# A change to a kernel

A Trainium2 kernel in Tile. Each change is traced through the code before it is run; then its result is given, and at the end why.

## The inputs

The reference program's inputs, by name, type and shape:

~~~text
x: float32 [64, 128, 128]
ctx_768: float32 [64, 77, 96]
L0_xattn_w_q: float32 [128, 1024]
L0_xattn_w_kv: float32 [96, 2048]
L0_xattn_w_out: float32 [1024, 128]
L0_xattn_b_out: float32 [128]
L0_ffn_router_w: float32 [8, 128]
L0_ffn_w1: float32 [8, 176, 128]
L0_ffn_w2: float32 [8, 128, 176]
L0_ffn_w3: float32 [8, 176, 128]
L0_ffn_sw1: float32 [176, 128]
L0_ffn_sw2: float32 [128, 176]
L0_ffn_sw3: float32 [176, 128]
~~~

## The kernel

This version passes the check below. Parts that the changes do not touch are left out, as marked.

~~~python
from contextlib import ExitStack
import concourse.bass as bass
import concourse.tile as tile
from concourse import mybir
from concourse._compat import with_exitstack
from concourse.masks import make_identity
F32 = mybir.dt.float32
BF16 = mybir.dt.bfloat16
I32 = mybir.dt.int32
AF = mybir.ActivationFunctionType
ALU = mybir.AluOpType
AX = mybir.AxisListType
B, NQ, D = 64, 128, 128
NKV, DC = 77, 96
KM, KS = 64, 16
KR = NKV - KM
KP = 2 * NKV
NH, HD = 16, 64
INNER = NH * HD
NT = 10
E, I = 8, 176
IR = I - 128
HI = 64 + IR
W1, W3, WR, W2F, W2R, WALL = 0, 128, 256, 256 + HI, 384 + HI, 512 + HI
G = 4
NG = B // G
SETS = (9, 5, 2)
KEPT = 7
QUAD = 4
def n_quads(n):
    return -(-(2 * n * G * NQ // 128 + E - 1) // QUAD)
T = G * NQ
EPS = 1e-5
AHEAD = 2
NAT = 2
NHR = 2
NX1 = 3
DW = D + 2
NOWHERE = -1.0
LEAST = 2.0**-126
SCALE = HD ** -0.5
# ... lines 42 to 59 left out
):
    nc = tc.nc
    PSUM = bass.MemoryType.PSUM
    const = ctx.enter_context(tc.tile_pool(name="const", bufs=1))
    grp = ctx.enter_context(tc.tile_pool(name="grp", bufs=2))
    dram = ctx.enter_context(tc.tile_pool(name="dram", bufs=1, space=bass.MemoryType.DRAM))
    small = ctx.enter_context(tc.tile_pool(name="small", bufs=3))
    ps_s = ctx.enter_context(tc.tile_pool(name="ps_s", bufs=1, space=PSUM))
    ps_g = ctx.enter_context(tc.tile_pool(name="ps_g", bufs=6, space=PSUM))
    bat = ctx.enter_context(tc.tile_pool(name="bat", bufs=2))
    ffn = ctx.enter_context(tc.tile_pool(name="ffn", bufs=2))
    per_set = ctx.enter_context(tc.tile_pool(name="per_set", bufs=2))
    def weights_of(engine, w, q, n, name):
        to = ffn.tile([128, WALL], F32, tag="w", name=f"{name}_{q}", bufs=2 * QUAD)
        to = to[:, : 4 * n].rearrange("p (m d) -> p m d", d=n)
        engine.dma_start(out=to, in_=w[:, 4 * q : 4 * (q + 1), :])
        return to
    wk, wq, wv, wo = {}, {}, {}, {}
    for q in range(2):
        wk[q] = weights_of(nc.sync, wkT, q, DC, "wk")
        wq[q] = weights_of(nc.scalar, wqT, q, D, "wq")
    def load_inputs(g):
        bs = slice(g * G, (g + 1) * G)
        cT = grp.tile([DC, G, NKV], F32, tag="cT", name=f"cT_{g}", bufs=2)
        nc.sync.dma_start(out=cT, in_=ctxT[:, bs, :])
        xg = grp.tile([128, G, D], F32, tag="xg", name=f"xg_{g}", bufs=2)
        nc.sync.dma_start(out=xg, in_=x[bs].rearrange("b t d -> t b d"))
        return xg, cT
    def load_first_keys(g):
        cM = grp.tile([DC, G // 2, 3 * KM], F32, tag="cM", name=f"cM_{g}", bufs=2)
        nc.sync.dma_start(out=cM, in_=ctxM[:, g * G // 2 : (g + 1) * G // 2, :])
        return cM
    def load_transposed(g):
        xgT = grp.tile([D, T], F32, tag="xgT", name=f"xgT_{g}", bufs=2)
        nc.sync.dma_start(
            out=xgT.rearrange("d (b t) -> d b t", t=NQ), in_=xT[:, g * G : (g + 1) * G, :]
        )
        return xgT
    def load_last_keys(g):
        cR = grp.tile([DC, 2 * G * KS], F32, tag="cR", name=f"cR_{g}", bufs=1)
        nc.sync.dma_start(out=cR.rearrange("c (b k) -> c b k", k=KS), in_=ctxR[:, g * G : (g + 2) * G, :])
        return cR
# ... lines 102 to 106 left out
    bo_sb = const.tile([128, D], F32, name="bo_sb")
    rw_sb = const.tile([D, E], F32, name="rw_sb")
    wsh_sb = const.tile([128, WALL], F32, name="wsh_sb")
    wx_sb = const.tile([128, E, WALL], F32, name="wx_sb")
# ... lines 111 to 113 left out
    def load_expert(e):
        nc.sync.dma_start(out=wx_sb[:, e, :], in_=wx[e * 128 : (e + 1) * 128, :])
    def keys_room(name):
        return grp.tile([D, QUAD * WALL], F32, tag="kx", name=name)
    ident = const.tile([128, 128], F32, name="ident")
    make_identity(nc, ident)
    mhalf = const.tile([128, G], F32, name="mhalf")
    nc.gpsimd.memset(mhalf, -0.5)
    ats = []
    for i in range(NAT):
        a = const.tile([128, 8 * (KM + KS)], F32, name=f"at_{i}")
# ... lines 125 to 129 left out
    rank = const.tile([128, G, E], F32, name="rank")
    upto = const.tile([128, E, E], F32, name="upto")
    first_row = const.tile([128, E], F32, name="first_row")
    block_no = const.tile([128, nb], F32, name="block_no")
    block_row = const.tile([128, nb], F32, name="block_row")
    ones = const.tile([128, 128], BF16, name="ones")
    before = const.tile([128, 128], BF16, name="before")
    dest = const.tile([128, 2 * G], F32, name="dest")
    hrs = [const.tile([128, T], F32, name=f"hr_{i}") for i in range(NHR)]
    nobody = const.tile([128, DW], F32, name="nobody")
    def iota(to, pattern, base, step):
        nc.gpsimd.iota(to, pattern, base=base, channel_multiplier=step, allow_small_or_imprecise_dtypes=True)
    def more_constants():
# ... lines 143 to 151 left out
        nc.gpsimd.affine_select(before, ones, [[1, 128]], ALU.is_gt, 0.0, base=0, channel_multiplier=-1)
# ... lines 153 to 157 left out
        for to in sent:
            nc.sync.dma_start(out=to[E * rows :, :], in_=nobody)
    sent = [dram.tile([E * rows + 128, DW], F32, name=f"sent_{i}") for i in range(len(SETS))]
    answers = [dram.tile([most * 2 * T + nb * 128, D], F32, name=f"answers_{i}") for i in range(len(SETS))]
    last_values = [dram.tile([128, NH * D], F32, name=f"last_values_{i}") for i in range(NG // 2)]
    parked = [dram.tile([128, G, D], F32, name=f"parked_{g}") for g in range(NG)]
    wkq_sb = const.tile([DC, NH, D], F32, name="wkq_sb")
    wvo_sb = const.tile([DC, NH, D], F32, name="wvo_sb")
    def bank(name, p=128):
        return ps_g.tile([128, 512], F32, tag="g", name=name)[:p]
# ... lines 168 to 180 left out
    def fold_keys(q):
        for hs, pw in folded(q, wk, wq, "pwq"):
            mean = small.tile([DC, 4], F32, tag="wmean", name=f"wmean_{hs.start}", bufs=2)
            nc.vector.tensor_reduce(mean, pw, AX.X, ALU.add)
            nc.vector.tensor_scalar(mean, mean, SCALE / D, None, ALU.mult)
            nc.vector.scalar_tensor_tensor(
                wkq_sb[:, hs, :],
                pw,
                SCALE,
                mean.rearrange("p (h o) -> p h o", o=1).broadcast_to([DC, 4, D]),
                ALU.mult,
                ALU.subtract,
            )
    def fold_values(q):
        for hs, pw in folded(q, wv, wo, "pwv"):
            nc.scalar.copy(wvo_sb[:, hs, :], pw)
    class Norm:
        def __init__(self, name, src):
            self.name, self.src = name, src
        def stats(self):
            st = small.tile([128, G, 6], F32, tag="st", name=f"st_{self.name}")
            self.mv = small.tile([128, G, 2], F32, tag="mv", name=f"mv_{self.name}")
            for b in range(G):
                nc.vector.bn_stats(st[:, b, :], self.src[:, b, :])
            for b in range(G):
                nc.vector.bn_aggr(self.mv[:, b, :], st[:, b, :])
            ve = small.tile([128, G], F32, tag="ve", name=f"ve_{self.name}")
            nc.vector.tensor_scalar(ve, self.mv[:, :, 1], EPS, None, ALU.add)
            self.rs = small.tile([128, G], F32, tag="rs", name=f"rs_{self.name}")
            nc.gpsimd.tensor_tensor(self.rs, ve, mhalf, ALU.pow)
        def scale(self, to):
            self.to = to
            shift = small.tile([128, G], F32, tag="shift", name=f"shift_{self.name}")
            nc.vector.scalar_tensor_tensor(shift, self.mv[:, :, 0], -1.0, self.rs, ALU.mult, ALU.mult)
            for b in range(G):
                nc.scalar.activation(
                    to[:, b, :],
                    self.src[:, b, :],
                    AF.Identity,
                    scale=self.rs[:, b : b + 1],
                    bias=shift[:, b : b + 1],
                )
        def transposed(self, tag):
            pt = bank(f"pxT_{self.name}")
            for b in range(G):
                nc.tensor.transpose(pt[:, b * 128 : (b + 1) * 128], self.to[:, b, :], ident)
            xT = grp.tile([D, T], F32, tag=tag, name=f"{tag}_{self.name}")
            nc.scalar.copy(xT, pt)
            return xT
    def over_keys(a, n=NKV):
        return a.rearrange("p r (j o) -> p r j o", o=1).broadcast_to([128, 2, 4, n])
    class Attention:
        def __init__(self, g):
            self.g = g
            self.xg, self.cT = inputs.pop(g)
            self.xgT = transposed.pop(g)
            self.norm = Norm(f"a{g}", self.xg)
            self.kx, self.vo, self.aT, self.sc, self.at = {}, {}, {}, {}, {}
        def residual(self):
            self.x1 = grp.tile([128, G, D], F32, tag="x1", name=f"x1_{self.g}", bufs=NX1)
            nc.gpsimd.tensor_tensor(
                self.x1, self.xg, bo_sb.rearrange("p (o d) -> p o d", o=1).broadcast_to([128, G, D]), ALU.add
            )
        def keys(self, p, i):
            if i == 0:
                self.kx[p] = keys_room(f"kx_{self.g}_{p}")[:, : NH * KP].rearrange("p (h k) -> p h k", k=KP)
            hs = slice(2 * i, 2 * (i + 1))
            pk = bank(f"pk_{self.g}_{p}_{i}")[:, : 2 * KP].rearrange("p (h k) -> p h k", k=KP)
            for k in range(2):
# ... lines 250 to 257 left out
        def scores(self, b, t):
# ... lines 259 to 261 left out
            ps = ps_s.tile([128, 2, 512], F32, tag="s", name=f"ps_{n}")
# ... lines 263 to 272 left out
            mx = small.tile([128, 2, 4], F32, tag="mx", name=f"mx_{n}")
            nc.vector.tensor_reduce(mx, sc, AX.X, ALU.max)
            self.sc[b, t] = at = bat.tile([128, 2, 4, NKV], F32, tag="sc", name=f"sc_{n}")
            nc.vector.tensor_tensor(at, sc, over_keys(mx), ALU.subtract)
        def exps(self, b, t):
            at = self.sc[b, t]
            nc.scalar.activation(at, at, AF.Exp, scale=self.norm.rs[:, b : b + 1])
        def weights(self, b, t):
            n = f"{self.g}_{b}_{t}"
            at = self.sc.pop((b, t))
            sm = small.tile([128, 2, 4], F32, tag="sm", name=f"sm_{n}")
            nc.vector.tensor_reduce(sm, at, AX.X, ALU.add)
            ri = small.tile([128, 2, 4], F32, tag="ri", name=f"ri_{n}")
            nc.vector.reciprocal(ri, sm)
            self.at[b, t] = to = ats[(2 * (self.g * G + b) + t) % NAT]
            main = to[:, : 8 * KM].rearrange("p (j r k) -> p r j k", r=2, j=4)
            if b % 2:
                for r in range(2):
                    nc.gpsimd.tensor_tensor(main[:, 1 - r], at[:, r, :, :KM], over_keys(ri, KM)[:, r], ALU.mult)
            else:
                nc.gpsimd.tensor_tensor(main, at[:, :, :, :KM], over_keys(ri, KM), ALU.mult)
            rest = to[:, 8 * KM : 8 * NKV].rearrange("p (k r j) -> p r j k", r=2, j=4)
            nc.gpsimd.tensor_tensor(rest, at[:, :, :, KM:], over_keys(ri, KR), ALU.mult)
        def values(self, p, i):
            bs = (2 * p, 2 * p + 1)
            if i == 0:
                for b in bs:
                    self.vo[b] = bat.tile([128, NT, D], F32, tag="vo", name=f"vo_{self.g}_{b}", bufs=4)
                    k = KS * (self.g % 2 * G + b)
                    nc.sync.dma_start(
                        out=self.vo[b][:, 8:, :],
                        in_=last_values[self.g // 2][k : k + KS, :].rearrange("k (s t d) -> (k s) t d", t=2, d=D),
                    )
                if p == 0:
                    self.cM = first_keys.pop(self.g)
            t, r = divmod(i, 2)
            h = 8 * t + 4 * r
            pv = bank(f"pv_{self.g}_{p}_{i}")
            nc.tensor.matmul(
                pv, self.cM[:, p, KM * r : KM * (r + 2)], wvo_sb[:, h : h + 4, :], start=True, stop=True
            )
            for half, b in enumerate(bs[::-1] if r else bs):
                rows = slice(KM * half, KM * (half + 1))
                nc.scalar.copy(self.vo[b][rows, 4 * t : 4 * (t + 1), :], pv[rows].rearrange("p (m d) -> p m d", d=D))
        def transposes(self, b, t):
            n = f"{self.g}_{b}_{t}"
            if t == 0:
                self.aT[b] = bat.tile([128, NT, NQ], F32, tag="aT", name=f"aT_{self.g}_{b}")
# ... lines 321 to 330 left out
        def out(self, b):
            vo, aT = self.vo.pop(b), self.aT.pop(b)
            py = bank(f"py_{self.g}_{b}")
            for m in range(NT):
                nc.tensor.matmul(py[:, :D], aT[:, m, :], vo[:, m, :], start=(m == 0), stop=(m == NT - 1))
            nc.vector.tensor_tensor(self.x1[:, b, :], py[:, :D], self.x1[:, b, :], ALU.add)
    def comparisons(name):
        return small.tile([128, max(T, E * nb)], F32, tag="c", name=name, bufs=1)
    def values_of_last(g, i, to=None):
        pn = bank(f"pn_{g}_{i}")
        nc.tensor.matmul(
            pn,
            last_keys[g],
            wvo_sb.rearrange("c (t s) d -> c s t d", t=2)[:, 2 * i : 2 * (i + 1)],
            start=True,
            stop=True,
        )
        vn = to or comparisons(f"vn_{g}_{i}")[:, :T]
        nc.scalar.copy(vn, pn)
        nc.scalar.dma_start(out=last_values[g // 2][:, T * i : T * (i + 1)], in_=vn)
    def wide(a, shape):
        return a.rearrange("p (b o) -> p b o", o=1).broadcast_to(shape)
    def tops(a, shape):
        return a.rearrange("p (o e) -> p o e", o=1).broadcast_to(shape)
    class Set:
        def __init__(self, i, start):
            self.i, self.start, self.n = i, start, SETS[i]
            self.quads = n_quads(self.n)
            self.count = None
            self.scatters = []
            self.answered = []
    hr_no = [0]
    def gated(name, up, silu=False):
# ... lines 364 to 367 left out
        a = ffn.tile([128, T], F32, tag="a", name=f"a_{name}")
        h = ffn.tile([128, T], F32, tag="h", name=f"h_{name}", bufs=3)
# ... lines 370 to 372 left out
        else:
            nc.scalar.activation(a, p1, AF.Tanh, scale=0.5)
            u = ffn.tile([128, T], F32, tag="u", name=f"u_{name}")
# ... lines 376 to 378 left out
    def gated_rest(name, up, silu=False):
        pr = bank(f"ph_{name}")
        up(pr, WR, HI)
        a = ffn.tile([128, T], F32, tag="a", name=f"ar_{name}")
        hr = hrs[hr_no[0] % NHR]
        hr_no[0] += 1
        if silu:
            nc.scalar.activation(a[64:HI], pr[:IR], AF.Silu)
            nc.vector.scalar_tensor_tensor(hr[:IR], a[64:HI], 2.0, pr[64:HI], ALU.mult, ALU.mult)
        else:
            nc.scalar.activation(a[:IR], pr[:IR], AF.Tanh, scale=0.5)
            u = ffn.tile([128, T], F32, tag="u", name=f"ur_{name}")
            nc.vector.scalar_tensor_tensor(u[64:HI], a[:IR], 1.0, pr[:IR], ALU.add, ALU.mult)
            nc.vector.tensor_tensor(hr[:IR], u[64:HI], pr[64:HI], ALU.mult)
        return hr
    class Router:
        def __init__(self, g, st, x1):
            self.g, self.st, self.x1 = g, st, x1
            self.j = g - st.start
            self.norm = Norm(f"f{g}", x1)
        def t3(self, tag):
            return small.tile([128, G, E], F32, tag=tag, name=f"{tag}_{self.g}", bufs=1)
        def t2(self, tag):
            return small.tile([128, G], F32, tag=tag, name=f"{tag}_{self.g}", bufs=1)
        def stats(self):
            self.norm.stats()
        def normed(self):
            self.pay = grp.tile([128, 2, G, DW], F32, tag="pay", name=f"pay_{self.g}", bufs=1)
            self.norm.scale(self.pay[:, 0, :, :D])
        def transpose(self):
            self.x2T = self.norm.transposed("x2T")
            nc.scalar.copy(self.pay[:, 1, :, :D], self.pay[:, 0, :, :D])
        def logits(self):
            pl = bank(f"pl_{self.g}")
            for b in range(G):
                nc.tensor.matmul(
                    pl[:, b * E : (b + 1) * E], self.x2T[:, b * NQ : (b + 1) * NQ], rw_sb, start=True, stop=True
                )
            self.lg = lg = self.t3("lg")
            nc.vector.tensor_copy(lg.rearrange("p b e -> p (b e)"), pl[:, : G * E])
            m = self.t2("gm")
            nc.vector.tensor_reduce(m, lg, AX.X, ALU.max)
            self.sc = sc = self.t3("gsc")
            nc.vector.tensor_tensor(sc, lg, wide(m, sc.shape), ALU.subtract)
            nc.scalar.activation(sc, sc, AF.Exp)
        def first_max(self, src, k):
            mk = self.t2(f"gm{k}")
            nc.vector.tensor_reduce(mk, src, AX.X, ALU.max)
            eq = self.t3("geq")
            nc.vector.tensor_tensor(eq, src, wide(mk, src.shape), ALU.is_equal)
            nc.vector.tensor_tensor(eq, eq, rank, ALU.mult)
            ik = self.t2(f"gi{k}")
            nc.vector.tensor_reduce(ik, eq, AX.X, ALU.max)
            nc.vector.tensor_tensor(self.oh[:, k], eq, wide(ik, src.shape), ALU.is_equal)
        def choose(self):
            sc = self.sc
            s = self.t2("gs")
            nc.vector.tensor_reduce(s, sc, AX.X, ALU.add)
            ri = self.t2("gri")
            nc.vector.reciprocal(ri, s)
            nc.vector.tensor_tensor(sc, sc, wide(ri, sc.shape), ALU.mult)
            nc.vector.scalar_tensor_tensor(sc, sc, LEAST, sc, ALU.is_ge, ALU.mult)
            self.oh = small.tile([128, 2, G, E], F32, tag="oh", name=f"oh_{self.g}", bufs=1)
            self.first_max(sc, 0)
        def choose_second(self):
            rest = self.t3("grest")
            nc.vector.scalar_tensor_tensor(rest, self.oh[:, 0], -2.0, self.sc, ALU.mult, ALU.add)
            self.first_max(rest, 1)
            self.sel = small.tile([128, G, E], BF16, tag="sel", name=f"sel_{self.g}", bufs=2)
            nc.vector.tensor_tensor(self.sel, self.oh[:, 0], self.oh[:, 1], ALU.add)
        def place(self):
# ... lines 450 to 468 left out
            pos = small.tile([128, 2 * G], F32, tag="pos", name=f"pos_{g}", bufs=1)
            for src, to, by in ((at, pos, 1.0), (self.lg, self.pay[:, :, :, D + 1].rearrange("p c b -> p c b"), 0.5)):
                m = small.tile([128, 2, G, E], F32, tag="picked", name=f"picked_{g}", bufs=2)
# ... lines 472 to 477 left out
            self.row = small.tile([128, 2 * G], I32, tag="row", name=f"row_{g}", bufs=2)
# ... lines 479 to 482 left out
            count = small.tile([128, E], BF16, tag="count", name=f"count_{g}", bufs=2)
            part = small.tile([128, E], F32, tag="part", name=f"part_{g}", bufs=1)
# ... lines 485 to 489 left out
            st.count = count
        def send(self, c, b):
            st = self.st
            i = c * G + b
            ins = nc.gpsimd.indirect_dma_start(
                out=sent[st.i],
                out_offset=bass.IndirectOffsetOnAxis(ap=self.row[:, i : i + 1], axis=0),
                in_=self.pay[:, c, b, :],
                in_offset=None,
            )
            for other in st.scatters:
                tc.declare_no_dep(ins.ins, other.ins, reason="rows of their own")
            st.scatters.append(ins)
        def up(self, to, c, m):
            nc.tensor.matmul(to[:m], wsh_sb[:, c : c + m], self.x2T, start=True, stop=True)
        def shared_up(self, silu=False):
            self.h = gated(f"s{self.g}", self.up, silu)
        def shared_rest(self, silu=False):
            self.hr = gated_rest(f"s{self.g}", self.up, silu)
        def shared_down(self):
            py = bank(f"pf_{self.g}")
            for b in range(G):
                ts = slice(b * NQ, (b + 1) * NQ)
                nc.tensor.matmul(py[:, ts], self.h[:, ts], wsh_sb[:, W2F:W2R], start=True, stop=False)
                nc.tensor.matmul(py[:, ts], self.hr[:, ts], wsh_sb[:, W2R:], start=False, stop=True)
            x1f = self.x1.rearrange("p b d -> p (b d)")
            nc.vector.scalar_tensor_tensor(x1f, py, 0.5, x1f, ALU.mult, ALU.add)
        def park(self):
            nc.sync.dma_start(out=parked[self.g], in_=self.x1)
    def values(a, most, engine=mybir.EngineType.SP):
        return nc.values_load_multi_w_load_instructions(
            a,
            engines=[engine],
            min_val=0,
            max_val=most,
            skip_runtime_bounds_check_because="counts and tables lie in this range whatever the inputs",
        )[1]
    def tables(st):
        n = st.i
        nq = QUAD * st.quads
        pc = bank(f"pc_{n}")[:, :E]
        nc.tensor.matmul(pc, ones, st.count, start=True, stop=True)
        def t(tag, *shape):
            return small.tile([128, *shape], F32, tag=tag, name=f"{tag}_{n}", bufs=1)
        cnt = t("cnt", E)
        nc.vector.tensor_copy(cnt, pc)
        end = small.tile([128, E], I32, tag="end", name=f"end_{n}", bufs=1)
        nc.vector.tensor_tensor(end, cnt, first_row, ALU.add)
        ends = values(end[0:1, : E // 2], E * rows - 128) + values(end[0:1, E // 2 :], E * rows - 128)
        for r0 in ends:
            ins = nc.sync.dma_start(out=sent[n][bass.ds(r0, 128), :], in_=nobody)
            for other in st.scatters:
                tc.declare_no_dep(ins.ins, other.ins, reason="rows of their own")
            st.scatters.append(ins)
        nj = st.n * G
        def c(n, m):
            to = comparisons(f"c_{st.i}_{n}_{m}")
            return to[:, : n * m].rearrange("p (n m) -> p n m", m=m)
        c1 = c(E, nj)
        nc.vector.tensor_tensor(c1, wide(cnt, c1.shape), tops(block_row[:, :nj], c1.shape), ALU.is_gt)
        blocks = t("blocks", E)
        nc.vector.tensor_reduce(blocks, c1, AX.X, ALU.add)
        c2 = c(E, E)
        nc.vector.tensor_tensor(c2, upto, tops(blocks, c2.shape), ALU.mult)
        last = t("last", E)
        nc.vector.tensor_reduce(last, c2, AX.X, ALU.add)
        c3 = c(nq, E)
        nc.vector.tensor_tensor(c3, wide(block_no[:, :nq], c3.shape), tops(last, c3.shape), ALU.is_ge)
        ex = t("ex", nq)
        nc.vector.tensor_reduce(ex, c3, AX.X, ALU.add)
        nc.vector.tensor_tensor(c3, c3, tops(blocks, c3.shape), ALU.mult)
        done = t("done", nq)
        nc.vector.tensor_reduce(done, c3, AX.X, ALU.add)
        r = t("r", nq)
        nc.vector.scalar_tensor_tensor(r, done, -128.0, block_row[:, :nq], ALU.mult, ALU.add)
        nc.vector.scalar_tensor_tensor(r, ex, float(rows), r, ALU.mult, ALU.add)
        st.from_row = per_set.tile([128, nq], I32, tag="from_row", name=f"from_row_{n}")
        nc.vector.tensor_scalar(st.from_row, r, float(E * rows), None, ALU.min)
        st.w_row = per_set.tile([128, nq], I32, tag="w_row", name=f"w_row_{n}")
        nc.vector.tensor_scalar(st.w_row, ex, float(E - 1), None, ALU.min)
    class Quad:
        def __init__(self, st, q):
            self.st, self.q, self.name = st, q, f"{st.i}_{q}"
        def load(self):
            st = self.st
            self.xb = ffn.tile([128, QUAD, DW], F32, tag="xb", name=f"xb_{self.name}", bufs=4)
            froms = values(st.from_row[0:1, QUAD * self.q : QUAD * (self.q + 1)], E * rows)
            for j in range(QUAD):
                ins = nc.sync.dma_start(out=self.xb[:, j, :], in_=sent[st.i][bass.ds(froms[j], 128), :])
                for other in st.scatters:
                    tc.add_manual_dep(
                        ins.ins,
                        other.ins.name,
                        mybir.DependencyInfo(mybir.DependencyClass.Sync, mybir.DependencyReason.DATA),
                        reason="rows of this block",
                    )
        def weights(self, room=None):
            self.w = []
            half = QUAD // 2
            for k, (engine, copy) in enumerate(
                ((mybir.EngineType.Activation, nc.scalar.copy), (mybir.EngineType.DVE, nc.vector.tensor_copy))
            ):
                first = QUAD * self.q + half * k
                for j, e in enumerate(values(self.st.w_row[0:1, first : first + half], E - 1, engine)):
                    if room is None:
                        w = ffn.tile([128, WALL], F32, tag="w", name=f"w_{self.name}_{half * k + j}", bufs=2 * QUAD)
                    else:
                        w = room[:, (half * k + j) * WALL : (half * k + j + 1) * WALL]
                    copy(w, wx_sb[:, bass.ds(e, 1), :].rearrange("p o w -> p (o w)"))
                    self.w.append(w)
        def transpose(self):
            pt = bank(f"pt_{self.name}")
            for j in range(QUAD):
                nc.tensor.transpose(pt[:, j * 128 : (j + 1) * 128], self.xb[:, j, :D], ident)
            self.xT = ffn.tile([D, T], F32, tag="xT", name=f"xT_{self.name}")
            nc.scalar.copy(self.xT, pt)
        def up(self, to, c, m):
            for j in range(QUAD):
                ts = slice(j * 128, (j + 1) * 128)
                nc.tensor.matmul(to[:m, ts], self.w[j][:, c : c + m], self.xT[:, ts], start=True, stop=True)
        def first(self, silu=False):
            self.h = gated(self.name, self.up, silu)
        def rest(self, silu=False):
            self.hr = gated_rest(self.name, self.up, silu)
        def down(self):
# ... lines 615 to 619 left out
            self.to = small.tile([128, QUAD], I32, tag="to", name=f"to_{self.name}")
            nc.vector.tensor_tensor(
                self.to, self.xb[:, :, D], block_row[:, QUAD * self.q : QUAD * (self.q + 1)], ALU.max
            )
            self.y = ffn.tile([128, QUAD, D], F32, tag="y", name=f"y_{self.name}")
            for j in range(QUAD):
                nc.scalar.mul(self.y[:, j, :], py[:, j * 128 : (j + 1) * 128], self.xb[:, j, D + 1 : D + 2])
        def answer(self, j):
            st = self.st
            ins = nc.gpsimd.indirect_dma_start(
                out=answers[st.i],
                out_offset=bass.IndirectOffsetOnAxis(ap=self.to[:, j : j + 1], axis=0),
                in_=self.y[:, j, :],
                in_offset=None,
            )
            for other in st.answered:
                tc.declare_no_dep(ins.ins, other.ins, reason="rows of their own")
            st.answered.append(ins)
    class Combine:
        def __init__(self, st, j, queue):
            self.st, self.j, self.queue = st, j, queue
        def load_x1(self):
            st, j = self.st, self.j
            self.ya = ffn.tile([128, 3, G, D], F32, tag="ya", name=f"ya_{st.i}_{j}", bufs=3)
            nc.sync.dma_start(out=self.ya[:, 0], in_=parked[st.start + j])
        def load_answers(self):
            st, j = self.st, self.j
            self.queue.dma_start(
                out=self.ya[:, 1:].rearrange("p c b d -> p (c b) d"),
                in_=answers[st.i][nb * 128 + j * 2 * T : nb * 128 + (j + 1) * 2 * T, :].rearrange(
                    "(p k) d -> p k d", p=128
                ),
            )
        def load(self):
            self.load_x1()
            self.load_answers()
        def add(self):
            for c in range(1, 3):
                nc.vector.tensor_tensor(self.ya[:, 0], self.ya[:, 0], self.ya[:, c], ALU.add)
        def store(self):
            g = self.st.start + self.j
            self.queue.dma_start(out=out[g * G : (g + 1) * G].rearrange("b t d -> t b d"), in_=self.ya[:, 0])
    units = [(g, b, t) for g in range(NG) for b in range(G) for t in range(2)]
    plan = {}
    def at(when, *steps):
        plan.setdefault(when, []).extend(steps)
    atts = {}
    routers = {}
    sets = []
    def attention_of(g):
        if g not in atts:
            atts[g] = Attention(g)
        return atts[g]
    def stats(g):
        attention_of(g).norm.stats()
    def residual(g):
        attention_of(g).residual()
    def pairs(step, n, k):
        pair, i = divmod(k, n)
        g, p = divmod(pair, G // 2)
        if g < NG:
            getattr(attention_of(g), step)(p, i)
    def keys(k):
        pairs("keys", 8, k)
    def values_of_first(k):
        pairs("values", 4, k)
    def load_group(g):
        inputs[g] = load_inputs(g)
    def load_first_keys_of(g):
        first_keys[g] = load_first_keys(g)
    def load_last_keys_of(g):
        last_keys[g] = load_last_keys(g)
    def load_transposed_group(g):
        transposed[g] = load_transposed(g)
    for g in range(NG):
# ... lines 695 to 697 left out
        if g + 1 < NG:
# ... lines 699 to 704 left out
            if g % 2:
                at(p - 8, lambda g=g: load_last_keys_of(g + 1))
                for i in range(4):
                    at(p + 2 + 2 * i, lambda g=g, i=i: values_of_last(g + 1, i))
    def route(g, step, *args):
        if g not in routers:
            routers[g] = Router(g, next(s for s in sets if s.start <= g < s.start + s.n), atts[g].x1)
        getattr(routers[g], step)(*args)
    def routing(g, p, *steps):
        for k, step in steps:
            at(p + k, lambda step=step: route(g, step))
    g = 0
    for i, n in enumerate(SETS):
        sets.append(Set(i, g))
        g += n
    assert g == NG
    for g in range(NG - 1):
        p = 16 * (g + 1)
        routing(g, p, (0, "stats"), (1, "normed"), (3, "transpose"), (4, "logits"), (5, "choose"), (6, "choose_second"))
    for st in sets:
        for g in range(st.start, min(st.start + st.n, NG - 1)):
            p = 16 * (g + 1)
            routing(g, p, (8, "place"), (11, "shared_up"), (12, "shared_rest"), (14, "shared_down"), (17, "park"))
            for k in range(4):
                for c in range(2):
                    at(p + 9 + k, lambda g=g, c=c, b=k: routers[g].send(c, b))
    end = 16 * NG
    for st in sets[:-1]:
        p = 16 * (st.start + st.n)
        at(p + 10, lambda st=st: tables(st))
        st.ready = p + 16
    for g in range(2, 2 + E):
        at(16 * g + 8, lambda e=g - 2: load_expert(e))
    kept = []
    for st, after in zip(sets, sets[1:]):
        quads = [Quad(st, q) for q in range(st.quads)]
        until = after.ready - 8 if after is not sets[-1] else end - 4
        if after is sets[-1]:
            quads, kept = quads[:-KEPT], quads[-KEPT:]
        for q, quad in enumerate(quads):
            p = st.ready + (until - st.ready) * q // (len(quads) - 1)
            at(p - 3, quad.load)
            at(p - 1, quad.weights)
            at(p, quad.transpose)
            at(p + 1, quad.first)
            at(p + 2, quad.rest)
            at(p + 4, quad.down)
            for j in range(QUAD):
                at(p + 5 + j // 2, lambda quad=quad, j=j: quad.answer(j))
        if after is not sets[-1]:
            for j in range(st.n):
                c = Combine(st, j, nc.sync)
                at(p + 7 + 2 * j, c.load)
                at(p + 10 + 2 * j, c.add)
                at(p + 11 + 2 * j, c.store)
    before_last, last_set = sets[-2:]
    steps = ("load", "weights", "transpose", "first", "rest", "down", "answer")
    def job_of(quad, n):
        job = {k: getattr(quad, k) for k in steps}
        if n % 4 > 1:
            job["weights"] = lambda: quad.weights(keys_room(f"w_{quad.name}"))
        if n > 1:
            job["first"] = lambda: quad.first(silu=True)
            job["rest"] = lambda: quad.rest(silu=True)
        job["answer"] = lambda: [quad.answer(j) for j in range(QUAD)]
        return job
    def last(step, *args):
        return lambda: route(NG - 1, step, *args)
    blocks = [job_of(quad, n) for n, quad in enumerate(kept + [Quad(last_set, q) for q in range(last_set.quads)])]
    shared = {
        "first": last("shared_up", True),
        "rest": last("shared_rest", True),
        "down": last("shared_down"),
        "answer": last("park"),
    }
    jobs = blocks[:KEPT] + [shared] + blocks[KEPT:]
    ahead_of = {
        0: [last("stats"), last("normed")],
        1: [last("transpose"), last("logits")],
        2: [last("choose"), last("choose_second")],
        3: [last("place")],
        4: [last("send", c, b) for b in range(G) for c in range(2)],
        5: [lambda: tables(last_set)],
    }
    for k, job in enumerate(jobs):
        if k and "weights" in job:
            ahead_of.setdefault(max(k - 2, 6) if k > KEPT else max(k - 2, 0), []).append(job["weights"])
    def ahead(k, step):
        ahead_of.setdefault(k, []).append(step)
    for j in range(before_last.n):
        c = Combine(before_last, j, nc.sync)
        k = KEPT + 2 + j
        ahead(k, c.load)
        ahead(k + 1, c.add)
        ahead(k + 2, c.store)
    for j, queue in zip(range(last_set.n), (nc.sync, nc.scalar)):
        c = Combine(last_set, j, queue)
        ahead(len(jobs), c.load_x1)
        ahead(len(jobs) + 1, c.load_answers)
        ahead(len(jobs) + 2 + j, c.add)
        ahead(len(jobs) + 2 + j, c.store)
    def ending():
        def do(k, step):
            if 0 <= k < len(jobs):
                jobs[k].get(step, lambda: None)()
        for k in range(max(ahead_of) + 1):
            do(k + 2, "load")
            for step in ahead_of.get(k, ()):
                step()
            do(k, "first")
            do(k + 1, "transpose")
            do(k, "rest")
            do(k - 1, "down")
            do(k - 1, "answer")
    at(end - 5, jobs[0]["load"])
    at(end - 3, jobs[1]["load"])
    at(end - 2, jobs[0]["weights"])
    at(end - 1, jobs[0]["transpose"])
    at(end + 4, ending)
    def run(when):
        for step in plan.pop(when, ()):
            step()
    def unit(k):
        g, b, t = units[k]
        return attention_of(g), b, t
    def start_unit(k, *between):
        a, b, t = unit(k)
        a.scores(b, t)
        for step in between:
            step()
        a.exps(b, t)
        a.weights(b, t)
    more_constants()
    fold_keys(0)
    fold_keys(1)
    stats(0)
    for k in range(4):
        keys(k)
# ... lines 843 to 848 left out
    for i, tag in enumerate(("a", "a", "u", "u")):
        values_of_last(0, i, ffn.tile([128, T], F32, tag=tag, name=f"vn_0_{i}"))
# ... lines 851 to 853 left out
        ahead = unit(k + AHEAD) if k + AHEAD < len(units) else None
# ... lines 855 to 872 left out
    last = {}
    for ins in list(nc.cur_bb.bb.instructions):
        before_it = last.get(ins.engine)
        if before_it is not None:
            tc.add_manual_dep(
# ... lines 878 to 882 left out
        last[ins.engine] = ins
# ... lines 884 to 887 left out
    def packed(w1, w3, w2):
        w = np.zeros((128, WALL), f)
        w[:, W1:W3] = w1[:128].T
        w[:, W3:WR] = w3[:128].T
        w[:, WR : WR + IR] = w1[128:].T
        w[:, WR + 64 : W2F] = w3[128:].T
        w[:, W2F:W2R] = w2[:, :128].T
        w[:IR, W2R:] = w2[:, 128:].T
        return w
# ... lines 897 to 901 left out
    def by_pair(w):
        return w.reshape(NH // 2, 128, -1).transpose(1, 0, 2)
# ... lines 904 to 919 left out
def kernel(**inputs):
# ... lines 921 to 926 left out
    for name, v in _laid_out(inputs).items():
        v = _np.ascontiguousarray(v)
        arrays[f"in_{name}_dram"] = v
        args.append(nc.dram_tensor(f"in_{name}_dram", v.shape, mybir.dt.from_np(v.dtype), kind="ExternalInput").ap())
    out = nc.dram_tensor("out_0_dram", (B, NQ, D), F32, kind="ExternalOutput").ap()
# ... lines 932 to 936 left out
~~~

## The check

Each version is built for the chip and then run in the instruction-level simulator with its race detector on. The run must end, and the outputs must be finite and agree with the reference within bounds. A version can fail by a data race, a semaphore race, a deadlock, NaN or inf, wrong values, a read of memory that it has not written, or a refusal by the build. The simulator fills memory that was never written with NaN and refuses most reads of bytes that still belong to an earlier tile. Tile gives a tile its slot at its first write; tiles of one tag take their slots in the order in which the code first writes them, while other ready work may be reordered; a deadlock over slots is found when the kernel is built.

## Change 1, to the kernel above

~~~diff
--- before.py
+++ after.py
@@ -25,7 +25,7 @@
 G = 4
 NG = B // G
 SETS = (9, 5, 2)
-KEPT = 7
+KEPT = 5
 QUAD = 4
 def n_quads(n):
     return -(-(2 * n * G * NQ // 128 + E - 1) // QUAD)
@@ -70,7 +70,7 @@
     ffn = ctx.enter_context(tc.tile_pool(name="ffn", bufs=2))
     per_set = ctx.enter_context(tc.tile_pool(name="per_set", bufs=2))
     def weights_of(engine, w, q, n, name):
-        to = ffn.tile([128, WALL], F32, tag="w", name=f"{name}_{q}", bufs=2 * QUAD)
+        to = ffn.tile([128, WALL], F32, tag="w", name=f"{name}_{q}", bufs=3 * QUAD)
         to = to[:, : 4 * n].rearrange("p (m d) -> p m d", d=n)
         engine.dma_start(out=to, in_=w[:, 4 * q : 4 * (q + 1), :])
         return to
@@ -197,36 +197,41 @@
     class Norm:
         def __init__(self, name, src):
             self.name, self.src = name, src
-        def stats(self):
-            st = small.tile([128, G, 6], F32, tag="st", name=f"st_{self.name}")
-            self.mv = small.tile([128, G, 2], F32, tag="mv", name=f"mv_{self.name}")
-            for b in range(G):
-                nc.vector.bn_stats(st[:, b, :], self.src[:, b, :])
-            for b in range(G):
-                nc.vector.bn_aggr(self.mv[:, b, :], st[:, b, :])
-            ve = small.tile([128, G], F32, tag="ve", name=f"ve_{self.name}")
-            nc.vector.tensor_scalar(ve, self.mv[:, :, 1], EPS, None, ALU.add)
-            self.rs = small.tile([128, G], F32, tag="rs", name=f"rs_{self.name}")
-            nc.gpsimd.tensor_tensor(self.rs, ve, mhalf, ALU.pow)
-        def scale(self, to):
+        def stats(self, bs=range(G)):
+            if 0 in bs:
+                self.st = small.tile([128, G, 6], F32, tag="st", name=f"st_{self.name}")
+                self.mv = small.tile([128, G, 2], F32, tag="mv", name=f"mv_{self.name}")
+                self.ve = small.tile([128, G], F32, tag="ve", name=f"ve_{self.name}")
+                self.rs = small.tile([128, G], F32, tag="rs", name=f"rs_{self.name}")
+            for b in bs:
+                nc.vector.bn_stats(self.st[:, b, :], self.src[:, b, :])
+            for b in bs:
+                nc.vector.bn_aggr(self.mv[:, b, :], self.st[:, b, :])
+            of = slice(bs[0], bs[-1] + 1)
+            nc.vector.tensor_scalar(self.ve[:, of], self.mv[:, of, 1], EPS, None, ALU.add)
+            nc.gpsimd.tensor_tensor(self.rs[:, of], self.ve[:, of], mhalf[:, of], ALU.pow)
+        def scale(self, to, bs=range(G)):
             self.to = to
-            shift = small.tile([128, G], F32, tag="shift", name=f"shift_{self.name}")
-            nc.vector.scalar_tensor_tensor(shift, self.mv[:, :, 0], -1.0, self.rs, ALU.mult, ALU.mult)
-            for b in range(G):
+            if 0 in bs:
+                self.shift = small.tile([128, G], F32, tag="shift", name=f"shift_{self.name}")
+            of = slice(bs[0], bs[-1] + 1)
+            nc.vector.scalar_tensor_tensor(
+                self.shift[:, of], self.mv[:, of, 0], -1.0, self.rs[:, of], ALU.mult, ALU.mult
+            )
+            for b in bs:
                 nc.scalar.activation(
                     to[:, b, :],
                     self.src[:, b, :],
                     AF.Identity,
                     scale=self.rs[:, b : b + 1],
-                    bias=shift[:, b : b + 1],
+                    bias=self.shift[:, b : b + 1],
                 )
-        def transposed(self, tag):
-            pt = bank(f"pxT_{self.name}")
-            for b in range(G):
+        def transposed(self, to, bs=range(G)):
+            pt = bank(f"pxT_{self.name}_{bs[0]}")
+            of = slice(bs[0] * 128, (bs[-1] + 1) * 128)
+            for b in bs:
                 nc.tensor.transpose(pt[:, b * 128 : (b + 1) * 128], self.to[:, b, :], ident)
-            xT = grp.tile([D, T], F32, tag=tag, name=f"{tag}_{self.name}")
-            nc.scalar.copy(xT, pt)
-            return xT
+            nc.scalar.copy(to[:, of], pt[:, of])
     def over_keys(a, n=NKV):
         return a.rearrange("p r (j o) -> p r j o", o=1).broadcast_to([128, 2, 4, n])
     class Attention:
@@ -297,7 +302,7 @@
             bs = (2 * p, 2 * p + 1)
             if i == 0:
                 for b in bs:
-                    self.vo[b] = bat.tile([128, NT, D], F32, tag="vo", name=f"vo_{self.g}_{b}", bufs=4)
+                    self.vo[b] = bat.tile([128, NT, D], F32, tag="vo", name=f"vo_{self.g}_{b}", bufs=3)
                     k = KS * (self.g % 2 * G + b)
                     nc.sync.dma_start(
                         out=self.vo[b][:, 8:, :],
@@ -400,22 +405,28 @@
             return small.tile([128, G, E], F32, tag=tag, name=f"{tag}_{self.g}", bufs=1)
         def t2(self, tag):
             return small.tile([128, G], F32, tag=tag, name=f"{tag}_{self.g}", bufs=1)
-        def stats(self):
-            self.norm.stats()
-        def normed(self):
-            self.pay = grp.tile([128, 2, G, DW], F32, tag="pay", name=f"pay_{self.g}", bufs=1)
-            self.norm.scale(self.pay[:, 0, :, :D])
-        def transpose(self):
-            self.x2T = self.norm.transposed("x2T")
+        def stats(self, bs=range(G)):
+            self.norm.stats(bs)
+        def normed(self, bs=range(G)):
+            if 0 in bs:
+                self.pay = grp.tile([128, 2, G, DW], F32, tag="pay", name=f"pay_{self.g}", bufs=1)
+            self.norm.scale(self.pay[:, 0, :, :D], bs)
+        def transpose(self, bs=range(G)):
+            if 0 in bs:
+                self.x2T = grp.tile([D, T], F32, tag="x2T", name=f"x2T_{self.g}")
+            self.norm.transposed(self.x2T, bs)
+        def twice(self):
             nc.scalar.copy(self.pay[:, 1, :, :D], self.pay[:, 0, :, :D])
-        def logits(self):
-            pl = bank(f"pl_{self.g}")
-            for b in range(G):
-                nc.tensor.matmul(
-                    pl[:, b * E : (b + 1) * E], self.x2T[:, b * NQ : (b + 1) * NQ], rw_sb, start=True, stop=True
-                )
-            self.lg = lg = self.t3("lg")
-            nc.vector.tensor_copy(lg.rearrange("p b e -> p (b e)"), pl[:, : G * E])
+        def logits(self, bs=range(G)):
+            if 0 in bs:
+                self.lg = self.t3("lg")
+            of = slice(bs[0], bs[-1] + 1)
+            pl = bank(f"pl_{self.g}_{bs[0]}")[:, : G * E].rearrange("p (b e) -> p b e", e=E)
+            for b in bs:
+                nc.tensor.matmul(pl[:, b, :], self.x2T[:, b * NQ : (b + 1) * NQ], rw_sb, start=True, stop=True)
+            nc.vector.tensor_copy(self.lg[:, of, :], pl[:, of, :])
+        def exps(self):
+            lg = self.lg
             m = self.t2("gm")
             nc.vector.tensor_reduce(m, lg, AX.X, ALU.max)
             self.sc = sc = self.t3("gsc")
@@ -592,7 +603,7 @@
                 first = QUAD * self.q + half * k
                 for j, e in enumerate(values(self.st.w_row[0:1, first : first + half], E - 1, engine)):
                     if room is None:
-                        w = ffn.tile([128, WALL], F32, tag="w", name=f"w_{self.name}_{half * k + j}", bufs=2 * QUAD)
+                        w = ffn.tile([128, WALL], F32, tag="w", name=f"w_{self.name}_{half * k + j}", bufs=3 * QUAD)
                     else:
                         w = room[:, (half * k + j) * WALL : (half * k + j + 1) * WALL]
                     copy(w, wx_sb[:, bass.ds(e, 1), :].rearrange("p o w -> p (o w)"))
@@ -636,29 +647,30 @@
                 tc.declare_no_dep(ins.ins, other.ins, reason="rows of their own")
             st.answered.append(ins)
     class Combine:
-        def __init__(self, st, j, queue):
-            self.st, self.j, self.queue = st, j, queue
-        def load_x1(self):
+        def __init__(self, st, j, queue=nc.sync, routers=None):
+            self.st, self.j, self.queue, self.routers = st, j, queue, routers
+            self.g = st.start + j
+        def load(self):
             st, j = self.st, self.j
-            self.ya = ffn.tile([128, 3, G, D], F32, tag="ya", name=f"ya_{st.i}_{j}", bufs=3)
-            nc.sync.dma_start(out=self.ya[:, 0], in_=parked[st.start + j])
-        def load_answers(self):
-            st, j = self.st, self.j
+            ya = ffn.tile([128, 3, G, D], F32, tag="ya", name=f"ya_{st.i}_{j}", bufs=2)
+            self.answers = ya[:, 1:]
+            if self.routers is None:
+                self.x1 = ya[:, 0]
+                self.queue.dma_start(out=self.x1, in_=parked[self.g])
+            else:
+                self.x1 = self.routers[self.g].x1
             self.queue.dma_start(
-                out=self.ya[:, 1:].rearrange("p c b d -> p (c b) d"),
+                out=self.answers.rearrange("p c b d -> p (c b) d"),
                 in_=answers[st.i][nb * 128 + j * 2 * T : nb * 128 + (j + 1) * 2 * T, :].rearrange(
                     "(p k) d -> p k d", p=128
                 ),
             )
-        def load(self):
-            self.load_x1()
-            self.load_answers()
         def add(self):
-            for c in range(1, 3):
-                nc.vector.tensor_tensor(self.ya[:, 0], self.ya[:, 0], self.ya[:, c], ALU.add)
+            for c in range(2):
+                nc.vector.tensor_tensor(self.x1, self.x1, self.answers[:, c], ALU.add)
         def store(self):
-            g = self.st.start + self.j
-            self.queue.dma_start(out=out[g * G : (g + 1) * G].rearrange("b t d -> t b d"), in_=self.ya[:, 0])
+            g = self.g
+            self.queue.dma_start(out=out[g * G : (g + 1) * G].rearrange("b t d -> t b d"), in_=self.x1)
     units = [(g, b, t) for g in range(NG) for b in range(G) for t in range(2)]
     plan = {}
     def at(when, *steps):
@@ -720,11 +732,13 @@
     assert g == NG
     for g in range(NG - 1):
         p = 16 * (g + 1)
-        routing(g, p, (0, "stats"), (1, "normed"), (3, "transpose"), (4, "logits"), (5, "choose"), (6, "choose_second"))
+        routing(g, p, (0, "stats"), (1, "normed"), (3, "transpose"), (3, "twice"), (4, "logits"), (4, "exps"), (5, "choose"), (6, "choose_second"))
     for st in sets:
         for g in range(st.start, min(st.start + st.n, NG - 1)):
             p = 16 * (g + 1)
-            routing(g, p, (8, "place"), (11, "shared_up"), (12, "shared_rest"), (14, "shared_down"), (17, "park"))
+            routing(g, p, (8, "place"))
+            if g < NG - 2:
+                routing(g, p, (11, "shared_up"), (12, "shared_rest"), (14, "shared_down"), (17, "park"))
             for k in range(4):
                 for c in range(2):
                     at(p + 9 + k, lambda g=g, c=c, b=k: routers[g].send(c, b))
@@ -738,7 +752,7 @@
     kept = []
     for st, after in zip(sets, sets[1:]):
         quads = [Quad(st, q) for q in range(st.quads)]
-        until = after.ready - 8 if after is not sets[-1] else end - 4
+        until = after.ready - 16 if after is not sets[-1] else end - 4
         if after is sets[-1]:
             quads, kept = quads[:-KEPT], quads[-KEPT:]
         for q, quad in enumerate(quads):
@@ -753,15 +767,15 @@
                 at(p + 5 + j // 2, lambda quad=quad, j=j: quad.answer(j))
         if after is not sets[-1]:
             for j in range(st.n):
-                c = Combine(st, j, nc.sync)
+                c = Combine(st, j)
                 at(p + 7 + 2 * j, c.load)
-                at(p + 10 + 2 * j, c.add)
-                at(p + 11 + 2 * j, c.store)
+                at(p + 9 + 2 * j, c.add)
+                at(p + 10 + 2 * j, c.store)
     before_last, last_set = sets[-2:]
     steps = ("load", "weights", "transpose", "first", "rest", "down", "answer")
     def job_of(quad, n):
         job = {k: getattr(quad, k) for k in steps}
-        if n % 4 > 1:
+        if n % 5 > 2:
             job["weights"] = lambda: quad.weights(keys_room(f"w_{quad.name}"))
         if n > 1:
             job["first"] = lambda: quad.first(silu=True)
@@ -771,36 +785,38 @@
     def last(step, *args):
         return lambda: route(NG - 1, step, *args)
     blocks = [job_of(quad, n) for n, quad in enumerate(kept + [Quad(last_set, q) for q in range(last_set.quads)])]
-    shared = {
-        "first": last("shared_up", True),
-        "rest": last("shared_rest", True),
-        "down": last("shared_down"),
-        "answer": last("park"),
+    def shared(g):
+        return {
+            "first": lambda: route(g, "shared_up", True),
+            "rest": lambda: route(g, "shared_rest", True),
+            "down": lambda: route(g, "shared_down"),
+        }
+    jobs = blocks[:3] + [shared(NG - 2)] + blocks[3:KEPT] + [shared(NG - 1)] + blocks[KEPT:]
+    most_of, rest_of = range(G - 1), range(G - 1, G)
+    at(end - 3, last("stats", most_of))
+    at(end - 2, last("normed", most_of))
+    at(end - 1, last("transpose", most_of), last("logits", most_of))
+    ahead_of = {
+        0: [last("stats", rest_of), last("normed", rest_of)],
+        1: [last("choose"), last("choose_second")],
+        2: [last("place"), last("twice")] + [last("send", c, b) for b in range(G) for c in range(2)],
+        4: [lambda: tables(last_set)],
     }
-    jobs = blocks[:KEPT] + [shared] + blocks[KEPT:]
-    ahead_of = {
-        0: [last("stats"), last("normed")],
-        1: [last("transpose"), last("logits")],
-        2: [last("choose"), last("choose_second")],
-        3: [last("place")],
-        4: [last("send", c, b) for b in range(G) for c in range(2)],
-        5: [lambda: tables(last_set)],
-    }
+    within = {0: [last("transpose", rest_of), last("logits", rest_of), last("exps")]}
     for k, job in enumerate(jobs):
         if k and "weights" in job:
-            ahead_of.setdefault(max(k - 2, 6) if k > KEPT else max(k - 2, 0), []).append(job["weights"])
+            ahead_of.setdefault(max(k - 2, 5 if k > KEPT + 1 else 0), []).append(job["weights"])
     def ahead(k, step):
         ahead_of.setdefault(k, []).append(step)
     for j in range(before_last.n):
-        c = Combine(before_last, j, nc.sync)
-        k = KEPT + 2 + j
+        c = Combine(before_last, j)
+        k = KEPT + 3 + j
         ahead(k, c.load)
         ahead(k + 1, c.add)
         ahead(k + 2, c.store)
     for j, queue in zip(range(last_set.n), (nc.sync, nc.scalar)):
-        c = Combine(last_set, j, queue)
-        ahead(len(jobs), c.load_x1)
-        ahead(len(jobs) + 1, c.load_answers)
+        c = Combine(last_set, j, queue, routers)
+        ahead(len(jobs) + 1, c.load)
         ahead(len(jobs) + 2 + j, c.add)
         ahead(len(jobs) + 2 + j, c.store)
     def ending():
@@ -812,6 +828,8 @@
             for step in ahead_of.get(k, ()):
                 step()
             do(k, "first")
+            for step in within.get(k, ()):
+                step()
             do(k + 1, "transpose")
             do(k, "rest")
             do(k - 1, "down")
@@ -820,7 +838,7 @@
     at(end - 3, jobs[1]["load"])
     at(end - 2, jobs[0]["weights"])
     at(end - 1, jobs[0]["transpose"])
-    at(end + 4, ending)
+    at(end + 2, ending)
     def run(when):
         for step in plan.pop(when, ()):
             step()
~~~

### Trace

1. Hunks in order.
- `KEPT` goes from 7 to 5.
- Tag `w` goes from 8 to 12 slots, at both allocation sites.
- `Norm.stats`, `scale` and `transposed` take a range `bs`. Tiles `st`, `mv`, `ve`, `rs` and `shift` are made when 0 is in `bs`.
- Tag `vo` goes from 4 to 3 slots.
- `Router` steps take `bs`, and `twice` and `exps` are split out.
- `ya` goes from 3 to 2 slots. `Combine` may add into `x1` directly, without `parked`.
- Group 14 loses its planned shared steps and park. Set 0's `until` is 8 earlier. Combine's add and store come one earlier.
- Rooms are used for `n % 5 > 2`. Jobs, `ahead_of` and `within` are rebuilt, and `ending` starts at `end + 2`.

2. Space. WALL = 512 + 112 = 624, so a `w` slot is 2496 B and four more cost 9984 B per partition. One `vo` slot frees 10·128·4 = 5120 B and one `ya` slot frees 3·4·128·4 = 6144 B, 11264 B together. The net is 1280 B less, so space is not a fault.

3. Numbers. NG = 16, end = 256, and sets start at 0, 9 and 14. `n_quads` gives 20, 12 and 6. Set 1 plans 12 − 5 = 7 quads over 240..252, spacing 2, and keeps 5. Jobs: 0-2 kept, 3 shared(14), 4-5 kept, 6 shared(15), 7-12 last set; 13 in all.

4. Do 12 `w` slots suffice? A quad holds four from p−1 to p+4. At spacing 2, quad q+2 takes its own at p+3 and q+3 at p+5, after q's down, so three quads are live at most. Job 0's weights at 254 take quad 4's slots (p = 248, down 252). Jobs 1 and 2 at `ending` k=0 take those of quads 5 and 6 (down 254 and 256). Non-room blocks n=5,6,7 are jobs 7,8,9, with weights at k=5,6,7; n=0,1,2 finished down at k=1,2,3. n=10 is job 12, at k=10, after job 7's down at k=8. This closes.

5. Rooms, two `kx` slots: n=3,4 at k=2,3 and n=8,9 at k=8,9. Jobs 4 and 5 do down at k=5 and 6. The earlier keys tiles belong to finished attention. Closed.

6. `xb`, four slots. A quad holds one from p−3 to p+4; q+4 loads at p+5. Job 0 loads at 251 after quad 3's down (250), and job 1 at 253 after quad 4's (252). Job 2 at k=0 follows quad 5's. Job 7 at k=5 follows job 1's down at k=2. Enough.

7. The fixed `hrs` pair is the place where values could be overwritten: may two other `rest` steps fall between a rest and its down? Set 0 now has spacing 64/19, at least 3, so a window p+2..p+4 holds at most one shared rest, and a shared window 12..14 holds at most one quad rest. In set 1 at spacing 2, plan[p+4] gets quad q's `down` before quad q+1's `rest`, and group 14's shared rest at 252 is removed. Group 13's lie at 236 and 238. In `ending`, `rest` of k comes before `down` of k−1, with alternate buffers. Closed.

8. Split norm for group 15: are batches 0..2 in x1 when `stats(most_of)` runs at 253? For earlier groups, stats at 16(g+1) read batch 3 in the passing version, so `out(3)` is traced before position 0 of the next group. Batch 2 comes two units, or 4 positions, earlier: before 252. `stats(rest_of)` runs at 258, after batch 3. The loop's lines are left out, but its period supports this.

9. Partial writes. `stats(range(3))` writes st, mv, ve and rs columns 0..2, and `range(3, 4)` writes column 3. `scale` uses the same slices. `transposed` with [3] writes pt[:, 384:512] and copies only that part. `logits` with [3] writes and reads pl[:, 3, :] only. Full `lg` is read by `exps` in `within[0]`, after both logits. `choose` is at k=1. At k=2 `place`, then `twice`, then the sends: pay's second copy is filled before it is sent. No unwritten read.

10. Tiles held across the split: `lg` and `pay` have one slot, but group 14 last reads them at 248 and in the sends up to 252; group 15 writes them at 254 and 255. `x2T` has two slots, and groups 14 and 15 keep one each until jobs 3 and 6. `x1` has three, and no later group asks for one. PSUM banks are not held across the split.

11. Tables: `place(15)` at k=2 sets `count`, and `tables(last_set)` is at k=4. The first last-set load is job 7 at k=5, and its weights are also at 5. `w_row` has an earlier writer.

12. Combine. Set 0 loads at 231+2j, after the last answers at 229 and 230; it stores at 234+2j, and j+2 loads at 235+2j. Two `ya` slots serve. Set 1 in `ending` loads at k=8..12; job 5 answers at k=6. At any k the list order is store j, add j+1, load j+2. The last set loads at k=14 after set 1's final store in the same list; job 12 answers at 13. `x1` got its shared part at k=4 and k=7, before the adds at 15 and 16. `ya[:, 0]` is then neither read nor needed, and `parked[14]` and `parked[15]` have no reader.

13. Silu for shared(14): h = 2·silu·up is visible in `gated_rest`, and `shared_down` scales by 0.5. It matches the tanh form.

14. `vo` with 3 slots. `values(p, 0)` first writes both tiles of a pair, so the second needs `out` of the previous pair's first batch. If that `out` waited for Activation copies issued later, and the end of the function pins each engine's order, a cycle would appear. `out(2P)` needs values step 4P+3; by step 8 it is traced by about unit 4P+2, so the lead of values is at least about 2, like `AHEAD`. At a lead of 2, the next pair's step 0 falls in unit 4P+2, where `out(2P)` is due: one old and two new tiles fit three slots. Even slightly before `out(2P)`, the load and the copies into `vo` would wait, and with them what follows on their engines, while the aT inputs would already be made. A greater lead would deadlock; the calling lines are left out, so this stays open.

15. Engine rules. Pool's `pow` works on SBUF only, and the added adds have SBUF operands starting at partition 0. The Trainium skill's page on PSUM bars Pool and DMA from PSUM; neither touches it here. PSUM copies are fp32.

16. Forecast. The printed lines give enough slots and earlier writers throughout. The riskiest new access is the first write of the pair's second `vo` tile with 3 slots, closed only by the inferred place of `out`, whose matmuls are the last use of the old tile. A slot deadlock there is the main remaining risk; a pass is likelier.

Verdict before the run: it passes the check (chance of passing: 77 in 100).

### Result

The version passed the check. It also gave the right result on a Trainium2 chip.

## Why change 1 passed

A near version deadlocked:

~~~text
DeadlockException: Deadlock detected!
Tile xb_1_9_11308 (needed by I-11318, InstDMACopy from kernel.py::589) is waiting for a slot of tag 'xb' of pool 'ffn' (bufs=4); all of that tag's slots are held by xb_1_5_10801, xb_1_6_10877, xb_1_7_10988, xb_1_8_11123.
Tile w_1_7_0_11148 (needed by I-11149, InstTensorCopy from kernel.py::609) is waiting for a slot of tag 'w' of pool 'ffn' (bufs=8); all of that tag's slots are held by w_1_5_0_10939, w_1_5_1_10941, w_1_5_2_10948, w_1_5_3_10950, w_1_6_0_11047, w_1_6_1_11049, w_1_6_2_11056, w_1_6_3_11058.
If the tiles on a line above must be live at the same time, raise bufs= for their tag or give some of them another tag.
[cut]
~~~

From that version to this one (the hunks that bear on the fault; 6 others are left out):

~~~diff
--- before.py
+++ after.py
@@ -26,5 +26,5 @@
 NG = B // G
 SETS = (9, 5, 2)
-KEPT = 6
+KEPT = 5
 QUAD = 4
 def n_quads(n):
@@ -71,5 +71,5 @@
     per_set = ctx.enter_context(tc.tile_pool(name="per_set", bufs=2))
     def weights_of(engine, w, q, n, name):
-        to = ffn.tile([128, WALL], F32, tag="w", name=f"{name}_{q}", bufs=2 * QUAD)
+        to = ffn.tile([128, WALL], F32, tag="w", name=f"{name}_{q}", bufs=3 * QUAD)
         to = to[:, : 4 * n].rearrange("p (m d) -> p m d", d=n)
         engine.dma_start(out=to, in_=w[:, 4 * q : 4 * (q + 1), :])
@@ -604,5 +604,5 @@
                 for j, e in enumerate(values(self.st.w_row[0:1, first : first + half], E - 1, engine)):
                     if room is None:
-                        w = ffn.tile([128, WALL], F32, tag="w", name=f"w_{self.name}_{half * k + j}", bufs=2 * QUAD)
+                        w = ffn.tile([128, WALL], F32, tag="w", name=f"w_{self.name}_{half * k + j}", bufs=3 * QUAD)
                     else:
                         w = room[:, (half * k + j) * WALL : (half * k + j + 1) * WALL]
@@ -752,5 +753,5 @@
     for st, after in zip(sets, sets[1:]):
         quads = [Quad(st, q) for q in range(st.quads)]
-        until = after.ready - 12 if after is not sets[-1] else end - 3
+        until = after.ready - 16 if after is not sets[-1] else end - 4
         if after is sets[-1]:
             quads, kept = quads[:-KEPT], quads[-KEPT:]
@@ -840,5 +839,5 @@
     at(end - 2, jobs[0]["weights"])
     at(end - 1, jobs[0]["transpose"])
-    at(end, ending)
+    at(end + 2, ending)
     def run(when):
         for step in plan.pop(when, ()):
~~~

The place most easily broken is the handover from planned quads to `ending`, which writes out the whole tail in one step. Each older quad must have its `down` written first, since that frees its `xb` and `w` slots.

Here set 1 plans seven quads with p from 240 to 252. The last `down` is at 256 and its answers at 257 and 258. They stand before `at(end + 2, ending)`, because the answers were put in the list for 258 first.

The near version had `KEPT = 6`, `end - 3` and `at(end, ending)`. Its six quads have p = 240, 242, 245, 247, 250, 253, so quad 5's `down` falls at 257, after the tail at 256. The message fits: `xb_1_9` (job 4, loaded at k=2) waits while `xb_1_5` holds a slot. `w_1_7_0` (job 1, weights at k=0) waits on eight slots held by quads 5 and 6.

Twelve `w` slots would meet that `w` request (not run). The rule, from the message and the check's text, is that tiles of one tag are first written in code order and a slot comes free only after its holder's last use.

The trace in hindsight. The forecast was right. Steps 4 and 6 decided it: they place the last `down` at 256 and find the reused `w` and `xb` slots that they name already released (step 6 passes over jobs 4 and 5, whose `xb` slots come from quad 6, `down` at 256, and job 0, `down` at k=1). The start of `ending` at `end + 2` is in step 1, and step 8 puts its k=0 at 258, but the comparison 256 < 258 is left implicit. Recounted: 1280 B saved, 13 jobs, `down` of the shared jobs at k=4 and k=7, and set 1's loads at k=8..12 all agree. Steps 8 and 14 rested on left-out loop lines. The pass settles step 14's doubt: three `vo` slots suffice for the real lead, which is not printed. It also supports step 8's order for batches 0..2.

To carry over. When a scheduled stream hands over to a block that writes its whole tail at one position, check that the last scheduled step that frees each shared tag is placed before that block, and recount it whenever the split, the end position or the start changes.
